# A change to a kernel

A Trainium2 kernel in Tile. Each change is traced through the code before it is run; then its result is given, and at the end why.

## The inputs

The reference program's inputs, by name, type and shape:

~~~text
x: float32 [1, 2048, 256]
ctx_2048: float32 [1, 1601, 512]
mask_S_fk1: float32 [2048]
mask_S_fk0: float32 [2048]
L0_xattn_Wq: float32 [256, 1024]
L0_xattn_Wk: float32 [512, 1024]
L0_xattn_Wv: float32 [512, 1024]
L0_xattn_Wo: float32 [1024, 256]
L0_xattn_bo: float32 [256]
L0_xattn_token_indices_A: int32 [2]
L0_xattn_token_indices_B: int32 [2]
L1_xattn_wq: float32 [256, 256]
L1_xattn_wk: float32 [512, 64]
L1_xattn_wv: float32 [512, 64]
L1_xattn_wo: float32 [256, 256]
L1_xattn_norm_w: float32 [256]
L2_xattn_Wq: float32 [256, 1024]
L2_xattn_Wk: float32 [512, 1024]
L2_xattn_Wv: float32 [512, 1024]
L2_xattn_Wo: float32 [1024, 256]
L2_xattn_bo: float32 [256]
L2_xattn_token_indices_A: int32 [2]
L2_xattn_token_indices_B: int32 [2]
L3_xattn_Wq: float32 [256, 1024]
L3_xattn_Wk: float32 [512, 1024]
L3_xattn_Wv: float32 [512, 1024]
L3_xattn_Wo: float32 [1024, 256]
L3_xattn_bo: float32 [256]
L3_xattn_token_indices_A: int32 [2]
L3_xattn_token_indices_B: int32 [2]
~~~

## The kernel

This version passes the check below. Parts that the changes do not touch are left out, as marked.

~~~python
from collections import deque
from contextlib import ExitStack
import concourse.bass as bass
import concourse.tile as tile
from concourse import mybir
from concourse.bass import ts
from concourse.masks import make_identity
from concourse._compat import with_exitstack
FP = mybir.dt.float32
BF = mybir.dt.bfloat16
I32 = mybir.dt.int32
AF = mybir.ActivationFunctionType
ALU = mybir.AluOpType
AX = mybir.AxisListType
PSUM = bass.MemoryType.PSUM
P = 128
QB = 512
SUPPRESS = 20.0
EPS = 1e-5
def spans(total, step):
    return [(a, min(step, total - a)) for a in range(0, total, step)]
@with_exitstack
def tile_cross_attention_stack(ctx: ExitStack, tc: tile.TileContext, t: dict, out: bass.AP):
    nc = tc.nc
    x, cond = t["x"], t["ctx_2048"]
    _, S, C = x.shape
    _, T, CT = cond.shape
    NQ = S // P
    NC = C // P
    NCT = CT // P
    NB = S // QB
    QT = QB // P
    TCH = spans(T, P)
    NT = len(TCH)
    TBK = spans(T, 512)
# ... lines 36 to 42 stand in the diff
    probs = ctx.enter_context(tc.tile_pool(name="probs", bufs=NP))
# ... lines 44 to 51 stand in the diff
    make_identity(nc, ident)
    ones = const.tile([P, P], FP, name="ones")
    nc.vector.memset(ones, 1.0)
    xs = const.tile([P, NB, NC, QB], FP, name="xs")
    x_rows = [probs.tile([P, QT, C], FP, name="p") for _ in range(NB)]
    for b in range(NB):
        nc.scalar.dma_start(
            out=x_rows[b], in_=x[0, ts(b, QB), :].rearrange("(n p) c -> p n c", p=P)
        )
    xT_dram = [dram.tile([NB, P, NC, QB], FP, name=f"xT{l}") for l in range(4)]
    ctxT_dram = dram.tile([P, NCT, T], FP, name="ctxT")
    NL = len(masked_names)
    NTOK = 4 * NL
    def token_numbers():
        idx = const.tile([P, NTOK], I32, name="tok_idx")
        for l, name in enumerate(masked_names):
            for s, which in ((0, "A"), (2, "B")):
                nc.sync.dma_start(
                    out=idx[:, 4 * l + s : 4 * l + s + 2],
                    in_=t[name + "token_indices_" + which]
                    .rearrange("(o s) -> o s", o=1).to_broadcast((P, 2)),
# ... lines 73 to 75 left out
        wrap = small.tile([P, NTOK], FP, name="wrap", bufs=1)
        nc.vector.tensor_scalar(wrap, tok, 0.0, float(T), ALU.is_lt, ALU.mult)
        nc.vector.tensor_tensor(tok, tok, wrap, ALU.add)
        return tok
    def key_order(tok):
        N = NT + NTAIL
        pos = probs.tile([P, N], FP, name="p")
        nc.gpsimd.iota(
            pos[:, :NT], pattern=[[P, NT]], base=0, channel_multiplier=1,
            allow_small_or_imprecise_dtypes=True,
        )
        nc.gpsimd.iota(
            pos[:, NT:], pattern=[[1, NTAIL]], base=TAIL, channel_multiplier=0,
# ... lines 89 to 95 left out
        before = probs.tile(square, FP, name="p")
# ... lines 97 to 103 left out
        keep = small.tile([P, NTOK], FP, name="keep", bufs=1)
        nc.vector.tensor_tensor(pair, across(tok), along(tok), ALU.is_equal)
        nc.vector.tensor_tensor(pair, pair, before, ALU.mult)
        nc.vector.tensor_reduce(first, pair, AX.X, ALU.max)
        nc.vector.tensor_scalar(first, first, 0.0, None, ALU.is_equal)
        nc.vector.scalar_tensor_tensor(first, tok, 0.0, first, ALU.is_ge, ALU.mult)
        nc.vector.scalar_tensor_tensor(first, tok, float(T), first, ALU.is_lt, ALU.mult)
        rank = const.tile([P, NTOK], FP, name="rank")
        nc.vector.tensor_tensor(pair, along(tok), across(tok), ALU.is_lt)
        nc.vector.tensor_tensor(pair, pair, along(first), ALU.mult)
        nc.vector.tensor_reduce(rank, pair, AX.X, ALU.add)
        count = small.tile([P, 1], FP, name="count", bufs=1)
        nc.vector.tensor_reduce(count, first, AX.X, ALU.add)
        where = small.tile([P, NTOK], FP, name="where", bufs=1)
        nc.vector.tensor_tensor(where, tok, rank, ALU.subtract)
        nc.vector.tensor_tensor(where, where, first, ALU.mult)
        nc.vector.tensor_scalar(keep, first, -4.0 * T, 4.0 * T, ALU.mult, ALU.add)
        nc.vector.tensor_tensor(where, where, keep, ALU.add)
        mine = small.tile([P, NTOK], FP, name="mine", bufs=1)
        nc.vector.tensor_tensor(mine, tok, first, ALU.mult)
        wide = [P, N, NTOK]
        def tokens_of(v):
            return v.rearrange("p (o j) -> p o j", o=1).to_broadcast(wide)
        def at_positions(v):
            return v.rearrange("p (n o) -> p n o", o=1).to_broadcast(wide)
        test = probs.tile(wide, FP, name="p")
        src = const.tile([P, N], FP, name="src")
        spec = probs.tile([P, N], FP, name="p")
        place = probs.tile([P, N], FP, name="p")
        nc.vector.tensor_tensor(test, at_positions(pos), tokens_of(where), ALU.is_ge)
        nc.vector.tensor_reduce(src, test, AX.X, ALU.add)
        nc.vector.tensor_tensor(src, src, pos, ALU.add)
        nc.vector.tensor_scalar(place, pos, count, float(T), ALU.add, ALU.subtract)
        nc.vector.scalar_tensor_tensor(src, place, 0.0, src, ALU.is_lt, ALU.mult)
        nc.vector.tensor_tensor(test, at_positions(place), tokens_of(rank), ALU.is_equal)
        nc.vector.tensor_tensor(test, test, tokens_of(mine), ALU.mult)
        nc.vector.tensor_reduce(spec, test, AX.X, ALU.add)
        nc.vector.tensor_tensor(src, src, spec, ALU.add)
        rows = const.tile([P, NT], I32, name="src_rows")
        nc.vector.tensor_copy(rows, src[:, :NT])
# ... lines 144 to 155 stand in the diff
        for c in range(4 * i, min(4 * i + 4, NT)):
            a, n = TCH[c]
            rows = probs.tile([P, CT], FP, name="p")
            nc.gpsimd.indirect_dma_start(
                out=rows[:n, :], out_offset=None, in_=cond[0],
                in_offset=bass.IndirectOffsetOnAxis(ap=src_rows[:n, c : c + 1], axis=0),
            )
            pt = ps_s.tile([P, NCT, P], FP, name="s")
            for k in range(NCT):
                nc.tensor.transpose(pt[:, k, :n], rows[:n, ts(k, P)], ident[:n, :n])
            for k, ct in zip(range(0, NCT, 2), tiles):
                to = ct[:, :, a - a0 : a - a0 + n]
                if k:
                    nc.vector.tensor_copy(to, pt[:, k : k + 2, :n])
                else:
                    nc.scalar.copy(to, pt[:, k : k + 2, :n])
        for k, ct in zip(range(0, NCT, 2), tiles):
            nc.sync.dma_start(out=ctxT_dram[:, k : k + 2, a0 : a0 + n0], in_=ct[:, :, :n0])
        return lambda k, b, m: tiles[k // 2][:, k % 2, b - a0 : b - a0 + m]
    MX, RA, RB, RE = 0, 3, 6, 9
    HALVES = (0, 64)
    max_keys = const.tile([P, P], BF, name="max_keys")
    tail_keys = [const.tile([P, NTAIL], BF, name=f"tail_keys{l}") for l in range(NL)]
    max_cols = const.tile([P, QT, P], FP, name="max_cols")
    bias_rows = const.tile([P, S], BF, name="bias_rows")
    def three_parts(src, shape, put):
        rest = src
        for i in range(2):
            part = small.tile([P, *shape], BF, name=f"part{i}")
            nc.vector.tensor_copy(part, rest)
            nc.vector.tensor_copy(put(i), part)
            less = small.tile([P, *shape], FP, name=f"less{i}")
            nc.vector.tensor_tensor(less, rest, part, ALU.subtract)
            rest = less
        nc.vector.tensor_copy(put(2), rest)
    def token_rows():
        masks = probs.tile([P, 2, NQ], FP, name="p")
        with nc.allow_non_contiguous_dma(reason="2048 values of a mask, once"):
# ... lines 194 to 213 left out
            pt = ps_m.tile([P, QT, P], FP, name="pm")
# ... lines 215 to 221 left out
        for l in range(NL):
            marks = probs.tile([P, 2, NTAIL], FP, name="p")
            for to, j in ((0, 0), (1, 2)):
                nc.vector.tensor_scalar(
                    marks[:, to, :], src_tail, tok[:, 4 * l + j : 4 * l + j + 1], None,
                    ALU.is_equal,
                )
                nc.vector.scalar_tensor_tensor(
                    marks[:, to, :], src_tail, tok[:, 4 * l + j + 1 : 4 * l + j + 2],
                    marks[:, to, :], ALU.is_equal, ALU.max,
# ... lines 232 to 234 left out
            nc.vector.tensor_scalar(tail_keys[l], only, row_of[:, 1:2], row_of[:, 0:1], ALU.mult, ALU.add)
            nc.vector.scalar_tensor_tensor(
                tail_keys[l], marks[:, 1, :], row_of[:, 2:3], tail_keys[l], ALU.mult, ALU.add
            )
    bo_of = []
    with nc.allow_non_contiguous_dma(reason="columns of 256 values"):
        for name in masked_names:
            bo_of.append(const.tile([P, NC], FP, name="bo_" + name))
            nc.gpsimd.dma_start(out=bo_of[-1], in_=t[name + "bo"].rearrange("(k p) -> p k", p=P))
    normw = const.tile([P, NC], FP, name="normw")
    with nc.allow_non_contiguous_dma(reason="one column of 256 values"):
# ... lines 246 to 249 left out
    for h, r in enumerate(HALVES):
        nc.gpsimd.tensor_copy(den_rows[:, h : h + 1], ident[:, r + 16 : r + 17])
        nc.gpsimd.memset(one_row[r : r + RA, :], 1.0)
    class Block:
        pass
    class Masked:
        BLOCKS, HEADS = 8, 2
        SUBS = [(0, 1)]
        def __init__(self, l):
            self.l, self.name = l, masked_names[l]
        def load(self, n):
            u = Block()
# ... lines 262 to 269 stand in the diff
                    in_=t[self.name + w][:, ts(n, P)].rearrange("(k p) f -> p k f", p=P),
                )
            return u
        def load_wo(self, u):
            u.wo = weights.tile([P, C], FP, name="wo")
            nc.sync.dma_start(out=u.wo, in_=t[self.name + "Wo"][ts(u.n, P), :])
        def wo(self, u, sub):
            return u.wo
        def key_groups(self, u, slices):
            def keys(i, k0, k1):
                a, n = TBK[i]
                if u.kT is None:
                    u.kT = heads.tile([P, T], FP, name="kT")
                if k0 == 0:
                    u.pk = ps_m.tile([P, 512], FP, name="pm")
                ct = slices["k", i]
                for k in range(k0, k1):
                    nc.tensor.matmul(
                        u.pk[:, :n], u.wk[:, k, :], ct(k, a, n),
                        start=(k == 0), stop=(k == NCT - 1),
                    )
                if k1 == NCT:
                    nc.scalar.copy(u.kT[:, a : a + n], u.pk[:, :n])
            def values(c, c0, c1):
                if u.v is None:
                    u.v = heads.tile([P, NT, P], FP, name="v")
                if c == c0:
                    u.pv = ps_m.tile([P, 2, P], FP, name="pm")
                a, m = TCH[c]
                ct = slices["v", c0]
                for k in range(NCT):
                    nc.tensor.matmul(
                        u.pv[:m, c - c0, :], ct(k, a, m), u.wv[:, k, :],
                        start=(k == 0), stop=(k == NCT - 1),
# ... lines 304 to 306 left out
            return self.projections(keys, values)
# ... lines 308 to 325 left out
        def unit_groups(self, unit):
            xt = unit.transposed_x()
            def queries(k):
                if k == 0:
                    unit.pq = ps_m.tile([P, QB], FP, name="pm")
                nc.tensor.matmul(
                    unit.pq, unit.u.wq[:, k, :], xt[:, k, :], start=(k == 0), stop=(k == NC - 1)
                )
                if k == NC - 1:
                    unit.q = heads.tile([P, QB], FP, name="q")
                    nc.scalar.mul(unit.q, unit.pq, 64 ** -0.5)
            return [[lambda k=k: queries(k) for k in range(NC)]]
    class Grouped:
# ... lines 339 to 341 left out
        OWN = 32
        ka = vs = None
        Q_PARTS = (0, 0, 0, 1, 1, 1, 2, 2)
        K_PARTS = (0, 1, 2, 0, 1, 2, 0, 1)
        def stackers(self, kind, parts):
            both = [const.tile([P, 4, 8, 16], BF, name=f"{kind}{x}") for x in "ab"]
            for x in both:
                nc.gpsimd.memset(x, 0.0)
            for j, part in enumerate(parts):
                half = 0 if part == 0 else 64
                nc.gpsimd.tensor_copy(
                    both[part // 2][:, :, j, :],
                    ident[:, half : half + 64].rearrange("p (h d) -> p h d", d=16),
                )
            return both
        def load(self, n):
            u = Block()
            u.layer, u.n = self, n
            u.kT = u.v = None
            if n == 0:
                self.sel_q = self.stackers("sel_q", self.Q_PARTS)
                self.sel_k = self.stackers("sel_k", self.K_PARTS)
                self.last_q = const.tile([P, 2, P], BF, name="last_q")
                self.last_k = const.tile([P, 4, P], BF, name="last_k")
                nc.gpsimd.memset(self.last_q, 0.0)
                nc.gpsimd.memset(self.last_k, 0.0)
                for h, r in enumerate(HALVES):
                    to = slice(r + self.OWN, r + self.OWN + 16)
                    for i in range(2):
                        j = 64 + 16 * self.SUBS[i][h]
                        nc.gpsimd.tensor_copy(self.last_q[:, i, to], ident[:, j : j + 16])
# ... lines 373 to 380 stand in the diff
                        in_=t[self.name + "wk"].rearrange("(k p) f -> p k f", p=P),
                    )
                nc.sync.dma_start(
                    out=self.wv, in_=t[self.name + "wv"].rearrange("(k p) f -> p k f", p=P)
                )
            u.wq = weights.tile([P, NC, 2, 64], FP, name="wq")
            for half in range(2):
                nc.sync.dma_start(
                    out=u.wq[:, :, half, :],
                    in_=t[self.name + "wq"][:, ts(n, 64)].rearrange("(k p) f -> p k f", p=P),
                )
            return u
        def load_wo(self, u):
            u.wo_of = weights.tile([P, 2, C], FP, name="wo")
            nc.gpsimd.memset(u.wo_of, 0.0)
            for i in range(2):
                for h, r in enumerate(HALVES):
                    j = 64 * u.n + 16 * self.SUBS[i][h]
                    nc.sync.dma_start(
                        out=u.wo_of[r : r + 16, i, :], in_=t[self.name + "wo"][j : j + 16, :]
                    )
        def wo(self, u, sub):
            return u.wo_of[:, sub, :]
        def split(self, src, a, b, scale):
            top = slice(64, P)
            nc.scalar.mul(a, src, scale)
            rest = work.tile([P, 512], FP, name="rest", bufs=1)
            less = rest[top, : src.shape[1]]
            nc.vector.scalar_tensor_tensor(
                less, src[top], scale, a[top], ALU.mult, ALU.subtract
            )
            nc.vector.tensor_copy(a[top], less)
            nc.vector.tensor_tensor(b[top], less, a[top], ALU.subtract)
        def stack(self, dst, sel, j, a, b):
            n = a.shape[1]
            ps = ps_m.tile([P, 512], FP, name="pm")
# ... lines 417 to 424 left out
        def key_groups(self, u, slices):
# ... lines 426 to 434 left out
            def keys(i, k0, k1):
                a, n = TBK[i]
                if self.ka is None:
                    self.ka = heads.tile([P, T], BF, name="ka", bufs=1)
                    self.kb = heads.tile([P, T], BF, name="kb", bufs=1)
                if k0 == 0:
                    u.pk = ps_m.tile([P, 512], FP, name="pm")
                ct = slices["k", i]
# ... lines 443 to 457 left out
                ps = ps_m.tile([P, 512], FP, name="pm")
# ... lines 459 to 465 left out
            def values(c, c0, c1):
                if self.vs is None:
                    self.vs = heads.tile([P, NT, 64], FP, name="vs", bufs=1)
                if c == c0:
                    u.pv = ps_m.tile([P, 2, 64], FP, name="pm")
                a, m = TCH[c]
                ct = slices["v", c0]
                for k in range(NCT):
                    nc.tensor.matmul(
                        u.pv[:m, c - c0, :], ct(k, a, m), self.wv[:, k, :],
                        start=(k == 0), stop=(k == NCT - 1),
# ... lines 477 to 479 left out
            def spread():
                begin_values()
                for r in HALVES:
                    for c0, n, m in ((0, NT - 1, P), (NT - 1, 1, TCH[-1][1])):
                        nc.gpsimd.tensor_copy(
                            u.v[:m, c0 : c0 + n, r : r + 16],
                            self.vs[:m, c0 : c0 + n, ts(u.n, 16)],
                        )
            first, second = Masked.projections(keys, values) if u.n == 0 else ([], [])
            for a, n in TBK:
                first.append((None, [lambda a=a, n=n: stacked(a, n)]))
                first.append((None, [lambda a=a, n=n: last(a, n)]))
            second.append((None, [spread]))
            return first, second
        def unit_groups(self, unit):
            u = unit.u
            found = []
            if unit.sub == 0:
                xt = unit.transposed_x()
                def queries(k):
                    if k == 0:
                        unit.pq = ps_m.tile([P, QB], FP, name="pm")
                    nc.tensor.matmul(
                        unit.pq, u.wq[:, k].rearrange("p h d -> p (h d)"), xt[:, k, :],
                        start=(k == 0), stop=(k == NC - 1),
                    )
                    if k == NC - 1:
                        u.qab = heads.tile([P, 2, QB], BF, name="q")
                        self.split(unit.pq, u.qab[:, 0, :], u.qab[:, 1, :], 16 ** -0.5)
# ... lines 509 to 515 stand in the diff
            def last():
                ps = ps_m.tile([P, QB], FP, name="pm")
# ... lines 518 to 524 stand in the diff
    def first_x(b):
        pt = ps_s.tile([P, NC, QB], FP, name="s")
        for k in range(NC):
            for q in range(QT):
                nc.tensor.transpose(pt[:, k, ts(q, P)], x_rows[b][:, q, ts(k, P)], ident)
        nc.scalar.copy(xs[:, b, 0, :], pt[:, 0, :])
# ... lines 531 to 541 stand in the diff
                nc.tensor.matmul(
                    pt, ones, held["x"][:, k, :], start=(k == 0), stop=(k == NC - 1)
                )
            held["rms"] = work.tile([P, QB], FP, name="rest", bufs=1)
            nc.vector.tensor_scalar(held["rms"], pt, 1.0 / C, EPS, ALU.mult, ALU.add)
            nc.scalar.activation(held["rms"], held["rms"], AF.Sqrt)
        def divide(q):
            part = ts(q, P)
            by = held["rms"][:, part]
            nc.vector.reciprocal(by, by)
            for k in range(NC):
                nc.vector.scalar_tensor_tensor(
                    held["x"][:, k, part], xs[:, b, k, part], normw[:, k : k + 1], by,
                    ALU.mult, ALU.mult,
# ... lines 556 to 561 stand in the diff
        for q in range(QT):
            for k in range(NC):
                nc.tensor.transpose(pt[:, q, ts(k, P)], xs[:, b, k, ts(q, P)], ident)
        rows = work.tile([P, QT, C], FP, name="ct", bufs=3)
        half = QT // 2
        nc.scalar.copy(rows[:, :half, :], pt[:, :half, :])
        nc.vector.tensor_copy(rows[:, half:, :], pt[:, half:, :])
        for q0 in (0, half):
            nc.sync.dma_start(
                out=out[0, b * QB + q0 * P : b * QB + (q0 + half) * P, :].rearrange(
                    "(n p) c -> p n c", p=P
# ... lines 573 to 578 stand in the diff
            self.layer = u.layer
            self.pair = self.layer.SUBS[sub]
            self.masked = isinstance(self.layer, Masked)
            self.p = [None] * NT
        @staticmethod
        def rows(h):
            return slice(64 * h, 64 * h + 64)
# ... lines 586 to 599 stand in the diff
            for h in range(2):
                r = self.rows(h)
                nc.tensor.matmul(
                    s[:m, h, :], self.u.kT[r, a : a + m], self.q[r, :],
                    start=True, stop=(a != TAIL),
                )
            if a == TAIL:
                for h in range(2):
                    r = self.rows(h)
                    nc.tensor.matmul(
                        s[:m, h, :], tail_keys[self.layer.l][r, :], bias_rows[r, ts(self.b, QB)],
                        start=False, stop=True,
                    )
            p = self.p[c] = probs.tile([P, 2, QB], FP, name="p")
            nc.scalar.copy(p[:m], s[:m])
            if c == 1:
                self.top = work.tile([P, 2, QB], FP, name="top", bufs=1)
# ... lines 617 to 626 stand in the diff
                todo = [(q, *TBK[k], 0)]
            else:
                todo = [(q, TAIL, NTAIL, q * NTAIL) for q in range(QT)]
            for q, a, n, at in todo:
                for h in range(2):
                    nc.tensor.matmul(
                        s[:, h, at : at + n], self.q8[:, h, ts(q, P)], self.u.k8[:, a : a + n],
                        start=True, stop=True,
                    )
            if i < full:
                nc.vector.tensor_reduce(self.top[:, :, q, k : k + 1], s, AX.X, ALU.max)
            else:
                nc.vector.tensor_reduce(
                    self.top[:, :, :, NK - 1],
                    s[:, :, : QT * NTAIL].rearrange("p h (q k) -> p h q k", k=NTAIL),
                    AX.X, ALU.max,
                )
        def maxima(self):
            ntop = self.ntop = small.tile([P, 2, QT], FP, name="ntop")
            if self.masked:
                pt = ps_s.tile([P, 2, QT, P], FP, name="s")
                for h in range(2):
# ... lines 649 to 668 stand in the diff
            rows = pt.rearrange("p a b -> p (a b)")
            for r in HALVES:
                nc.vector.tensor_copy(self.max_rows[r : r + RA, :], rows[r : r + RA, :])
# ... lines 672 to 679 stand in the diff
                p = self.p[c]
                nc.scalar.activation(p[:m], p[:m], AF.Exp)
                if c == 1:
                    self.sums = work.tile([P, 2, QB], FP, name="sums")
                    nc.gpsimd.tensor_tensor(self.sums, self.p[0], p, ALU.add)
# ... lines 685 to 691 stand in the diff
                )
            for h in range(2):
                r = self.rows(h)
                nc.tensor.matmul(
                    s[:m, h, :], u.k9[r, a : a + m], self.max_rows[r, :], start=False, stop=True
                )
            p = self.p[c] = probs.tile([P, 2, QB], FP, name="p")
            nc.scalar.activation(p[:m], s[:m], AF.Exp)
        def values(self, c):
            u = self.u
            _, m = TCH[c]
            if c == 0:
                self.po = ps_o.tile([P, QB], FP, name="po")
            for h in range(2):
                r = self.rows(h)
                nc.tensor.matmul(
                    self.po[r, :], u.v[:m, c, r], self.p[c][:m, h, :],
                    start=(c == 0), stop=(c == NT - 1),
                )
            if c == NT - 1:
                self.oT = work.tile([P, QB], FP, name="oT", bufs=1)
                nc.scalar.copy(self.oT, self.po)
        @property
        def last(self):
            return self.sub == len(self.layer.SUBS) - 1
        def denominators(self):
            rden = self.rden = small.tile([P, 2, QT], FP, name="rden")
            if self.masked:
                pt = ps_s.tile([P, 2, QT, P], FP, name="s")
                for h in range(2):
                    for q in range(QT):
                        nc.tensor.transpose(pt[:, h, q, :], self.sums[:, h, ts(q, P)], ident)
                nc.vector.tensor_reduce(rden, pt, AX.X, ALU.add)
                nc.vector.reciprocal(rden, rden)
            else:
                pd = ps_m.tile([P, QT, 2], FP, name="pm")
                for q in range(QT):
                    nc.tensor.matmul(
# ... lines 730 to 752 stand in the diff
                nc.vector.scalar_tensor_tensor(to, py, bo, to, ALU.add, ALU.add)
# ... lines 754 to 762 stand in the diff
    src_rows, src_tail = key_order(tok)
    def run(group):
        for piece in group:
            piece()
    units = []
    for i, (l, n) in enumerate(blocks):
        for b in range(NB):
            for sub in range(len(layers[l].SUBS)):
                units.append((i, b, sub))
    of = {}
    def unit_of(k):
        if k not in of:
            i, b, sub = units[k]
            of[k] = Unit(blocks[i][0], made[blocks[i]], b, sub)
        return of[k]
    for b in range(NB):
        first_x(b)
        keep(0, b)
        if b == 0:
            for group in layers[0].unit_groups(unit_of(0)):
                run(group)
    slices = {}
    first, second = layers[0].key_groups(made[0, 0], slices)
    for i in range(NK):
        ct = first_context_slice(i)
        a, n = TBK[i]
        for (kind, j, at, _), group in first + second:
            if a <= at < a + n:
                slices[kind, j] = ct
                run(group)
    layers[0].load_wo(made[0, 0])
    class Pieces:
        def __init__(self):
            self.now, self.urgent, self.fill, self.later = deque(), deque(), deque(), deque()
            self.credit = 0.0
        def pop(self):
# ... lines 799 to 812 stand in the diff
            for queue in queues:
                while queue:
                    run(queue.popleft())
        def left(self):
            queues = (self.urgent, self.fill, self.later)
            return len(self.now) + sum(len(g) for queue in queues for g in queue)
    pieces = Pieces()
    def start_block(i):
        if i + 1 == len(blocks):
            return
# ... lines 823 to 848 stand in the diff
        second[-1][0] = head
        grouped = i and not isinstance(layers[blocks[i - 1][0]], Masked)
        (pieces.later if grouped else pieces.fill).extend(first)
        pieces.later.extend(second)
    def after(k):
        i, b, _ = units[k]
        l, n = blocks[i]
        if n + 1 < layers[l].BLOCKS or not of[k].last:
            return []
        if l + 1 == len(layers):
            return [[lambda: rows_out(b)]]
# ... lines 860 to 869 stand in the diff
        scoring = unit_of(ka) if ka < len(units) else None
        exping = of[kb] if 0 <= kb < len(units) else None
        valuing = of[kv] if 0 <= kv < len(units) else None
        if scoring and ca == 0:
            pieces.flush(pieces.urgent)
            i, b, sub = units[ka]
# ... lines 876 to 918 stand in the diff
    last = {}
    order = mybir.DependencyInfo(mybir.DependencyClass.NoSync, mybir.DependencyReason.DATA)
    for ins in nc.cur_bb.bb.instructions:
        if ins.engine in (nc.tensor.engine, nc.scalar.engine, nc.vector.engine):
            if ins.engine in last:
                tc.add_manual_dep(ins, last[ins.engine].name, order, reason="written order")
            last[ins.engine] = ins
_PARTS = {
    "L0_xattn_": ["Wq", "Wk", "Wv", "Wo", "bo", "token_indices_A", "token_indices_B"],
    "L1_xattn_": ["wq", "wk", "wv", "wo", "norm_w"],
    "L2_xattn_": ["Wq", "Wk", "Wv", "Wo", "bo", "token_indices_A", "token_indices_B"],
# ... lines 930 to 932 left out
def kernel(**inputs):
# ... lines 934 to 940 left out
    for name in _INS:
        a = _np.ascontiguousarray(inputs[name])
        arrays[f"in_{name}_dram"] = a
        aps[name] = nc.dram_tensor(
            f"in_{name}_dram", a.shape, _mybir.dt.from_np(a.dtype), kind="ExternalInput"
        ).ap()
    shape = arrays["in_x_dram"].shape
    out = nc.dram_tensor("out_0_dram", shape, _mybir.dt.float32, kind="ExternalOutput").ap()
# ... lines 949 to 952 left out
~~~

## The check

Each version is built for the chip and then run in the instruction-level simulator with its race detector on. The run must end, and the outputs must be finite and agree with the reference within bounds. A version can fail by a data race, a semaphore race, a deadlock, NaN or inf, wrong values, a read of memory that it has not written, or a refusal by the build. The simulator fills memory that was never written with NaN and refuses most reads of bytes that still belong to an earlier tile. Tile gives a tile its slot at its first write; tiles of one tag take their slots in the order in which the code first writes them, while other ready work may be reordered; a deadlock over slots is found when the kernel is built.

## Change 1, to the kernel above

~~~diff
--- before.py
+++ after.py
@@ -36,7 +36,7 @@
     NK = len(TBK)
     TAIL, NTAIL = TBK[-1]
     masked_names = ["L0_xattn_", "L2_xattn_", "L3_xattn_"]
-    NP = 17
+    NP = 19
     const = ctx.enter_context(tc.tile_pool(name="const", bufs=1))
     weights = ctx.enter_context(tc.tile_pool(name="weights", bufs=2))
     heads = ctx.enter_context(tc.tile_pool(name="heads", bufs=2))
@@ -44,8 +44,7 @@
     work = ctx.enter_context(tc.tile_pool(name="work", bufs=2))
     small = ctx.enter_context(tc.tile_pool(name="small", bufs=2))
     dram = ctx.enter_context(tc.tile_pool(name="dram", bufs=1, space=bass.MemoryType.DRAM))
-    ps_s = ctx.enter_context(tc.tile_pool(name="ps_s", bufs=2, space=PSUM))
-    ps_b = ctx.enter_context(tc.tile_pool(name="ps_b", bufs=1, space=PSUM))
+    ps_s = ctx.enter_context(tc.tile_pool(name="ps_s", bufs=3, space=PSUM))
     ps_o = ctx.enter_context(tc.tile_pool(name="ps_o", bufs=1, space=PSUM))
     ps_m = ctx.enter_context(tc.tile_pool(name="ps_m", bufs=1, space=PSUM))
     ident = const.tile([P, P], FP, name="ident")
@@ -144,12 +143,12 @@
         return rows, src[:, NT:]
     def context_slice(a, n):
         step = NCT if n <= 256 else NCT // 2
-        tiles = []
-        for k in range(0, NCT, step):
-            ct = work.tile([P, step, 2 * QB // step], FP, name="ct", bufs=3)
+        tiles = {}
+        def load(k):
+            tiles[k] = ct = work.tile([P, step, 2 * QB // step], FP, name="ct", bufs=3)
             nc.sync.dma_start(out=ct[:, :, :n], in_=ctxT_dram[:, k : k + step, a : a + n])
-            tiles.append(ct)
-        return lambda k, b, m: tiles[k // step][:, k % step, b - a : b - a + m]
+        loads = [lambda k=k: load(k) for k in range(0, NCT, step)]
+        return lambda k, b, m: tiles[k - k % step][:, k % step, b - a : b - a + m], loads
     def first_context_slice(i):
         tiles = [probs.tile([P, 2, 512], FP, name="p") for _ in range(NCT // 2)]
         a0, n0 = TBK[i]
@@ -262,8 +261,8 @@
             u.layer, u.n = self, n
             u.kT = u.v = None
             u.wq = weights.tile([P, NC, P], FP, name="wq")
-            u.wk = weights.tile([P, NCT, P], FP, name="wk")
-            u.wv = weights.tile([P, NCT, P], FP, name="wv")
+            u.wk = weights.tile([P, NCT, P], FP, name="wk", bufs=1)
+            u.wv = weights.tile([P, NCT, P], FP, name="wv", bufs=1)
             for to, w in ((u.wq, "Wq"), (u.wk, "Wk"), (u.wv, "Wv")):
                 nc.sync.dma_start(
                     out=to,
@@ -373,8 +372,8 @@
                     for g in range(4):
                         j = 64 + 16 * g
                         nc.gpsimd.tensor_copy(self.last_k[:, g, to], ident[:, j : j + 16])
-                self.wk = weights.tile([P, NCT, 2, 64], FP, name="wk")
-                self.wv = weights.tile([P, NCT, 64], FP, name="wv")
+                self.wk = weights.tile([P, NCT, 2, 64], FP, name="wk", bufs=1)
+                self.wv = weights.tile([P, NCT, 64], FP, name="wv", bufs=1)
                 for half in range(2):
                     nc.sync.dma_start(
                         out=self.wk[:, :, half, :],
@@ -509,7 +508,7 @@
                 found.append([lambda k=k: queries(k) for k in range(NC)])
             def stacked(h):
                 if h == 0:
-                    unit.q8 = work.tile([P, 2, QB], BF, name="q8", bufs=3)
+                    unit.q8 = work.tile([P, 2, QB], BF, name="q8", bufs=2)
                 self.stack(
                     unit.q8[:, h, :], self.sel_q, unit.pair[h], u.qab[:, 0, :], u.qab[:, 1, :]
                 )
@@ -518,7 +517,7 @@
                 nc.tensor.matmul(
                     ps, self.last_q[64:, unit.sub, :], u.qab[64:, 1, :], start=True, stop=True
                 )
-                unit.max_rows = work.tile([P, QB], BF, name="max_rows", bufs=3)
+                unit.max_rows = work.tile([P, QB], BF, name="max_rows", bufs=2)
                 nc.scalar.copy(unit.max_rows, ps)
             return found + [[lambda: stacked(0)], [lambda: stacked(1)], [last]]
     layers = [Masked(0), Grouped(), Masked(1), Masked(2)]
@@ -531,11 +530,13 @@
         nc.vector.tensor_copy(xs[:, b, 1, :], pt[:, 1, :])
     def keep(l, b):
         nc.sync.dma_start(out=xT_dram[l][b], in_=xs[:, b])
+        return True
     def normalize(l, b):
         held = {}
         def squares():
-            held["x"] = work.tile([P, NC, QB], FP, name="xT")
+            held["x"] = work.tile([P, NC, QB], FP, name="xT", bufs=1)
             nc.scalar.activation(held["x"], xs[:, b], AF.Square)
+            return True
         def rms():
             pt = ps_m.tile([P, QB], FP, name="pm")
             for k in range(NC):
@@ -556,6 +557,7 @@
                 )
             if q == QT - 1:
                 nc.sync.dma_start(out=xT_dram[l][b], in_=held["x"])
+            return True
         return [[squares], [rms], *([lambda q=q: divide(q)] for q in range(QT))]
     def rows_out(b):
         pt = ps_s.tile([P, QT, C], FP, name="s")
@@ -573,6 +575,13 @@
                 ),
                 in_=rows[:, q0 : q0 + half, :],
             )
+    def on_all_partitions(cols, to):
+        rows = dram.tile([2, P, QT], FP, name="cols", bufs=4)
+        with nc.allow_non_contiguous_dma(reason="1024 values, four at a time"):
+            nc.sync.dma_start(out=rows.rearrange("h p q -> p h q"), in_=cols)
+        for tile_, heads_ in to:
+            src = rows[heads_].rearrange("(o h) p q -> o (h p q)", o=1)
+            nc.sync.dma_start(out=tile_, in_=src.to_broadcast(tile_.shape))
     class Unit:
         def __init__(self, l, u, b, sub):
             self.l, self.u, self.b, self.sub = l, u, b, sub
@@ -586,14 +595,14 @@
         def transposed_x(self):
             if self.masked and self.u.n == 0:
                 return xs[:, self.b]
-            xt = work.tile([P, NC, QB], FP, name="xT")
+            xt = work.tile([P, NC, QB], FP, name="xT", bufs=1)
             nc.sync.dma_start(out=xt, in_=xT_dram[self.l][self.b])
             return xt
-        def scores(self, c, spare):
+        def scores(self, c):
             if self.masked:
                 self.masked_scores(c)
             else:
-                self.grouped_scores(c, spare)
+                self.grouped_scores(c)
         def masked_scores(self, c):
             a, m = TCH[c]
             s = ps_s.tile([P, 2, QB], FP, name="s")
@@ -617,10 +626,10 @@
                 nc.vector.tensor_tensor(self.top, s, self.p[0], ALU.max)
             elif c:
                 nc.vector.tensor_tensor(self.top[:m], s[:m], self.top[:m], ALU.max)
-        def grouped_scores(self, i, spare):
+        def grouped_scores(self, i):
             if i == 0:
                 self.top = small.tile([P, 2, QT, NK], FP, name="row_top")
-            s = spare()
+            s = ps_s.tile([P, 2, QB], FP, name="s")
             full = QT * (NK - 1)
             if i < full:
                 q, k = divmod(i, NK - 1)
@@ -649,20 +658,14 @@
                     for q in range(QT):
                         nc.tensor.transpose(pt[:, h, q, :], self.top[:, h, ts(q, P)], ident)
                 nc.vector.tensor_reduce(ntop, pt, AX.X, ALU.max, negate=True)
+                less = work.tile([P, 2, P, QT], FP, name="less")
+                on_all_partitions(ntop, [(less.rearrange("n h p q -> n (h p q)"), slice(0, 2))])
+                self.less = less.rearrange("n h p q -> n h q p")
             else:
                 nc.vector.tensor_reduce(ntop, self.top, AX.X, ALU.max, negate=True)
                 by_half = max_cols.rearrange("p q (h c) -> p h q c", h=2)
                 three_parts(ntop, [2, QT], lambda i: by_half[:, :, :, MX + i])
-        def maxima_spread(self):
-            if self.masked:
-                self.less = ps_b.tile([P, 2, QB], FP, name="b")
-                for h in range(2):
-                    for q in range(QT):
-                        nc.tensor.transpose(
-                            self.less[:, h, ts(q, P)],
-                            self.ntop[:, h, q : q + 1].to_broadcast((P, P)), ident,
-                        )
-                return
+        def maxima_rows(self):
             pt = ps_s.tile([P, QT, P], FP, name="s")
             for q in range(QT):
                 nc.tensor.transpose(pt[:, q, :], max_cols[:, q, :], ident)
@@ -672,8 +675,9 @@
         def subtract(self, c):
             if self.masked:
                 m = TCH[c][1]
-                nc.vector.tensor_tensor(self.p[c][:m], self.p[c][:m], self.less[:m], ALU.add)
-        def exp(self, c, spare):
+                p = self.p[c][:m].rearrange("n h (q p) -> n h q p", p=P)
+                nc.vector.tensor_tensor(p, p, self.less[:m], ALU.add)
+        def exp(self, c):
             u = self.u
             a, m = TCH[c]
             if self.masked:
@@ -685,7 +689,7 @@
                 elif c:
                     nc.gpsimd.tensor_tensor(self.sums[:m], self.sums[:m], p[:m], ALU.add)
                 return
-            s = spare()
+            s = ps_s.tile([P, 2, QB], FP, name="s")
             for h in range(2):
                 nc.tensor.matmul(
                     s[:m, h, :], u.k8[:, a : a + m], self.q8[:, h, :], start=True, stop=False
@@ -730,23 +734,20 @@
                         pd[:, q, :], self.oT[:, ts(q, P)], den_rows, start=True, stop=True
                     )
                 nc.vector.reciprocal(rden, pd.rearrange("p q h -> p h q"))
-            self.by = work.tile([P, QT, 2, 64], FP, name="by", bufs=1)
-            nc.gpsimd.tensor_copy(
-                self.by,
-                rden.rearrange("p h (q o) -> p q h o", o=1).to_broadcast((P, QT, 2, 64)),
+            by = work.tile([P, P, QT], FP, name="by", bufs=1)
+            on_all_partitions(
+                rden,
+                [(by[self.rows(h)].rearrange("r p q -> r (p q)"), slice(h, h + 1)) for h in range(2)],
             )
+            self.by = by.rearrange("r p q -> r q p")
         def divide(self):
-            pr = ps_m.tile([P, QB], FP, name="pm")
-            for q in range(QT):
-                nc.tensor.transpose(
-                    pr[:, ts(q, P)], self.by[:, q].rearrange("p h o -> p (h o)"), ident
-                )
-            self.o = work.tile([P, QB], FP, name="o", bufs=1)
-            nc.vector.tensor_tensor(self.o, pr, self.oT, ALU.mult)
+            oT = self.oT.rearrange("r (q p) -> r q p", p=P)
+            nc.vector.tensor_tensor(oT, oT, self.by, ALU.mult)
+            return True
         def project(self, k):
             py = ps_m.tile([P, QB], FP, name="pm")
             wo = self.layer.wo(self.u, self.sub)
-            nc.tensor.matmul(py, wo[:, ts(k, P)], self.o, start=True, stop=True)
+            nc.tensor.matmul(py, wo[:, ts(k, P)], self.oT, start=True, stop=True)
             to = xs[:, self.b, k, :]
             if self.masked and self.u.n == self.layer.BLOCKS - 1:
                 bo = bo_of[self.layer.l][:, k : k + 1]
@@ -754,9 +755,7 @@
             else:
                 nc.vector.tensor_tensor(to, py, to, ALU.add)
         def finish_groups(self):
-            return [[self.denominators], [self.divide]] + [
-                [lambda k=k: self.project(k)] for k in range(NC)
-            ]
+            return [[self.divide]] + [[lambda k=k: self.project(k)] for k in range(NC)]
     blocks = [(l, n) for l, layer in enumerate(layers) for n in range(layer.BLOCKS)]
     tok = token_numbers()
     made = {(0, 0): layers[0].load(0)}
@@ -799,14 +798,14 @@
             if not self.now:
                 queue = self.urgent or self.fill
                 if not queue:
-                    return
+                    return False
                 self.now.extend(queue.popleft())
-            self.now.popleft()()
+            return self.now.popleft()()
         def step(self, share):
             self.credit = min(self.credit + share, 2.0)
             while self.credit >= 1.0:
-                self.pop()
-                self.credit -= 1.0
+                if not self.pop():
+                    self.credit -= 1.0
         def flush(self, *queues):
             while self.now:
                 self.now.popleft()()
@@ -823,26 +822,25 @@
         l, n = blocks[i + 1]
         layer = layers[l]
         nxt = made[l, n] = layer.load(n)
-        slices = {}
-        ahead = deque()
-        def load(name):
-            if name in ahead:
-                ahead.remove(name)
-                kind, c, a, width = name
-                slices[kind, c] = context_slice(a, width)
+        slices, loads = {}, deque()
         def with_loads(queue):
             found = []
             for name, group in queue:
                 if name:
-                    ahead.append(name)
-                def head(name=name, piece=group[0]):
-                    load(name)
-                    if name and ahead:
-                        load(ahead[0])
-                    piece()
-                found.append([head, *group[1:]])
+                    kind, c, a, width = name
+                    slices[kind, c], tiles = context_slice(a, width)
+                    loads.extend(tiles)
+                    each = len(group) // len(tiles)
+                    def read(j, piece, each=each):
+                        piece()
+                        if (j + 1) % each == 0 and loads:
+                            loads.popleft()()
+                    group = [lambda j=j, piece=piece, r=read: r(j, piece) for j, piece in enumerate(group)]
+                found.append(list(group))
             return found
         first, second = map(with_loads, layer.key_groups(nxt, slices))
+        for _ in range(min(3, len(loads))):
+            loads.popleft()()
         def head(piece=second[-1][0]):
             layer.load_wo(nxt)
             piece()
@@ -860,10 +858,10 @@
         if isinstance(layers[l + 1], Masked):
             return [[lambda: keep(l + 1, b)]]
         return normalize(l + 1, b)
-    DELAY, LAG = 2, 1
+    DELAY, LAG = 4, 1
     N = len(units) * NT
-    turn = 0
-    for step in range(N + NT + DELAY + LAG):
+    due = {}
+    for step in range(N + NT + DELAY + LAG + 8):
         ka, ca = divmod(step, NT)
         kb, cb = divmod(step - NT - DELAY, NT)
         kv, cv = divmod(step - NT - DELAY - LAG, NT)
@@ -876,43 +874,37 @@
             if b == 0 and sub == 0:
                 pieces.flush(pieces.fill, pieces.later)
                 start_block(i)
-        three = not (scoring and scoring.masked) and not (exping and exping.masked)
-        def spare():
-            nonlocal turn
-            turn += 1
-            if three and turn % 3 == 0:
-                return ps_b.tile([P, 2, QB], FP, name="b")
-            return ps_s.tile([P, 2, QB], FP, name="s")
-        top = of[ka - 1] if ka and ca < 2 and ka - 1 < len(units) else None
+        top = of[ka - 1] if 0 < ka <= len(units) else None
         if step == 3:
             pieces.flush()
             token_rows()
         if exping:
             exping.subtract(cb)
         if scoring:
-            scoring.scores(ca, spare)
+            scoring.scores(ca)
         if exping:
-            exping.exp(cb, spare)
+            exping.exp(cb)
         if top and ca == 0:
             top.maxima()
         if valuing:
             valuing.values(cv)
-        if top and ca == 1:
-            top.maxima_spread()
+        if top and ca == 2 and not top.masked:
+            top.maxima_rows()
         if scoring and ca == 2 and ka + 1 < len(units):
             ahead = unit_of(ka + 1)
-            pieces.urgent.extend(ahead.layer.unit_groups(ahead))
+            due.setdefault(step + 2, []).extend(ahead.layer.unit_groups(ahead))
         if valuing and cv == NT - 1:
-            pieces.urgent.extend(valuing.finish_groups())
-            pieces.urgent.extend(after(kv))
+            due.setdefault(step + 2, []).append([valuing.denominators])
+            due.setdefault(step + 6, []).extend(valuing.finish_groups() + after(kv))
+        pieces.urgent.extend(due.pop(step, ()))
         if scoring and ca == 4 and units[ka - 1][:1] == units[ka][:1] != units[ka - 2][:1]:
             pieces.fill.extend(pieces.later)
             pieces.later.clear()
-        if scoring and not (top and top.masked):
+        if scoring and not (top and top.masked and ca == 0):
             i, b, sub = units[ka]
             after_this = sum(u[0] == i for u in units[ka + 1 : ka + 8])
-            steps = NT - ca + (NT - 2) * after_this
-            pieces.step(max(1.0, (pieces.left() + 6 * after_this) / steps))
+            steps = NT - ca + (NT - 1) * after_this
+            pieces.step((pieces.left() + 5 * after_this) / steps)
         elif not scoring:
             pieces.step(1.0)
     pieces.flush(pieces.urgent)
~~~

### Trace

1. Hunks in order.
- `NP` 17 to 19: slots of `probs` tag `p`.
- `ps_b` is gone and `ps_s` goes from 2 to 3 slots.
- `context_slice` returns a reader and a list of deferred loads, tag `ct`, bufs 3.
- `wk`, `wv`: bufs 2 to 1, in both classes.
- `q8`, `max_rows`: bufs 3 to 2.
- `keep`, `squares`, `divide` return True; `xT` goes to bufs 1.
- `on_all_partitions`: DRAM tag `cols` (bufs 4), out and back by sync DMA.
- `scores` and `exp` lose `spare`; all their tiles come from `ps_s`.
- Masked maxima now go through DRAM into SBUF `less`. `maxima_spread` becomes `maxima_rows`, at `ca == 2`.
- `by` is filled by DMA, `divide` works in place on `oT`, and tile `o` is gone.
- `finish_groups` loses `denominators`, which is queued separately.
- `Pieces.pop` returns a value; `step` charges for pieces that return something false.
- `start_block` deals loads out by count. `DELAY` 2 to 4; a `due` dictionary; 8 more steps.

2. Sizes. The old `NP` fits one live `p` per step from `scores` to `values`: NT + DELAY + LAG + 1 = 17 gives NT = 13. The new count is 13 + 4 + 1 + 1 = 19, equal to the new `NP`. With 13 chunks, NK = 4 and `full` = 12, so grouped items run 0..12.

3. PSUM. An `s` tile [P, 2, 512] fp32 is 4 KiB, two banks. Three of them make 6 banks, plus `po` 1 and `pm` 1, which is 8. PSUM has 8 banks of 2 KiB per partition, as the Trainium skill states in "PSUM — Partial Sum Buffer". It fits.

4. SBUF per partition. `p` +8 KiB and `less` +8 KiB. `wk` -4, `wv` -4, `xT` -4, `q8` -2, `max_rows` -1, `o` -2. `by` stays at 2 KiB. The net is -1 KiB, so space does not refuse the build.

5. Are the new operands legal? `rows[heads_]` with `slice(0, 2)` becomes [1, 1024], broadcast to [P, 1024], the shape of `less` flattened. With `slice(h, h + 1)` it is [1, 512] against a 64-row view of `by`. DRAM is written as h, p, q, so `by` and `less` come back p-major, and both are re-viewed as q p before use. The DRAM write and reads are tracked through one tile. `tensor_tensor(oT, oT, self.by)` has both inputs starting at partition 0. All of this holds.

6. Single `wk` slot. `start_block(i)` runs after `flush(fill, later)`, so every key and value matmul of block i is already written when `layer.load` writes the next `wk`. The DMA waits only on earlier matmuls. Closed by that flush.

7. Deferred `ct` loads. Three are written at once, and each later one follows the last piece that reads the oldest. A 512-wide key slice uses step 4 and two tiles, keyed 0 and 4; `tiles[k - k % step]` finds them. The exact group lengths come from `projections`, whose lines are left out. `rows_out` shares `ct`, but it runs only for the last block, when `start_block` has returned without loads. No cycle appears.

8. Single `xT` slot. Queries of unit k+1 become due at ca 4 of unit k, while `normalize` becomes due at ca 10. `urgent` is a FIFO and is flushed at ca 0, so the uses do not interleave. Is `xT_dram[1][0]` written before its read? The values of the b = 0 unit U end at 13U + 30, which is ca 4 of U+2. Normalization is due at ca 10 and flushed at ca 0 of U+3. The read for the first grouped unit is written at ca 2 of unit U+NB-1, which works for NB = 4. With NB = 2 the old schedule would already have read it before any write.

9. `later` and `v`. Values of a block's last unit K end at 13K + 30, which is 17 steps after the next block's start and so ca 4 of its second unit. `valuing.values(cv)` comes before the `ca == 4` extension in the same step. The second pool slot is therefore available in written order.

10. `q8` with two slots: how many are live? Take consecutive grouped units k-1, k, k+1. `exp(c)` of k-1 runs when step - 13 - 4 = 13(k-1) + c, so step = 13k + 4 + c. c = 0 falls at ca 4 of unit k, c = 8 at ca 12, c = 9 at ca 0 of unit k+1, and c = 12 at ca 3 of unit k+1. Each reads `self.q8[:, h, :]` in a matmul. `grouped_scores(0)` of unit k+1, at its ca 0, reads `q8(k+1)`. `q8(k)` is still held for its own exps, which start at ca 4 of unit k+1. So `q8(k-1)`, `q8(k)` and `q8(k+1)` are needed together at ca 0..3, against `bufs=2`.

11. Can the scheduler get around it? `q8(k+1)` is first written by `stacked(0)`, due from ca 4 of unit k and forced out by `pieces.flush(pieces.urgent)` at ca 0 of unit k+1. Its slot belongs to `q8(k-1)`, whose last readers are the `exp` matmuls of c = 9..12. Those are written after `scoring.scores(ca)` at ca 0, which needs `q8(k+1)`.
The closing loop of the kernel adds "written order" dependencies between successive instructions of TensorE, and of ScalarE and VectorE as well. The scores matmul of k+1 therefore has to precede `exp(12)` of k-1 on TensorE, and it waits on the write, which waits on the slot, which waits on `exp(12)`. The cycle is closed whichever engine copies inside `stack` (those lines are left out).

12. Does it really arise? It takes three grouped units in succession. `Grouped` has more than one sub per b: `last_q` and `wo_of` have two, and `unit.sub == 0` guards the queries. With at least two b's and several blocks, many occur. `max_rows` has the same span: `last` writes it in unit k with `nc.scalar.copy`, and the `exp` matmuls of k-1 read theirs until ca 3 of unit k+1. That is a second, independent cycle. Masked units use neither tag.

13. Weighing. Banks, bytes, `p` slots and DRAM layouts come out right. The two tags cut to two slots are each one short, for every schedule the added order allows. The failure does not depend on timing, and a slot deadlock is found when the kernel is built, before any value is computed. The forecast is a deadlock over `q8` (and `max_rows`) among the grouped units.

Verdict before the run: it deadlocks (chance of passing: 4 in 100).

### Result

The version deadlocked.

~~~text
DeadlockException: Deadlock detected!
Tile wk_15620 (needed by I-15623, InstDMACopy from kernel.py::267) is waiting for a slot of tag 'wk' (without tag= or offset=, a tile's tag is its name) of pool 'weights' (bufs=1); all of that tag's slots are held by wk_13616.
Tile wo_9279 (needed by I-9280, InstMemset from kernel.py::394) is waiting for a slot of tag 'wo' (without tag= or offset=, a tile's tag is its name) of pool 'weights' (bufs=2); all of that tag's slots are held by wo_6751, wo_7808.
Tile wq_9739 (needed by I-9740, InstDMACopy from kernel.py::387) is waiting for a slot of tag 'wq' (without tag= or offset=, a tile's tag is its name) of pool 'weights' (bufs=2); all of that tag's slots are held by wq_6804, wq_7822.
Tile ct_14164 (needed by I-14165, InstDMACopy from kernel.py::149) is waiting for a slot of tag 'ct' (without tag= or offset=, a tile's tag is its name) of pool 'work' (bufs=3); all of that tag's slots are held by ct_13621, ct_13623, ct_13625.
Tile wv_15621 (needed by I-15624, InstDMACopy from kernel.py::267) is waiting for a slot of tag 'wv' (without tag= or offset=, a tile's tag is its name) of pool 'weights' (bufs=1); all of that tag's slots are held by wv_13617.
Tile v_11669 (needed by I-11670, InstMemset from kernel.py::431) is waiting for a slot of tag 'v' (without tag= or offset=, a tile's tag is its name) of pool 'heads' (bufs=2); all of that tag's slots are held by v_7814, v_9285.
Tile q8_8186 (needed by I-8190, InstTensorCopy from kernel.py::423) is waiting for a slot of tag 'q8' (without tag= or offset=, a tile's tag is its name) of pool 'work' (bufs=2); all of that tag's slots are held by q8_7633, q8_7903.
Tile pm_8217 (needed by I-8218, InstMatmult from kernel.py::416) is waiting for a slot of tag 'pm' (without tag= or offset=, a tile's tag is its name) of pool 'ps_m' (bufs=1); all of that tag's slots are held by pm_8187.
[cut]
~~~

## Trying a fix

Steps 10 to 12 found this fault. The message's q8_8186 waits for a slot of 'q8' in pool 'work' (bufs=2), held by q8_7633 and q8_7903: the third grouped unit. The printed message is cut; `max_rows` has the same three-unit span, so both tags need three slots.

~~~diff
--- before.py
+++ after.py
@@ -509,5 +509,5 @@
             def stacked(h):
                 if h == 0:
-                    unit.q8 = work.tile([P, 2, QB], BF, name="q8", bufs=2)
+                    unit.q8 = work.tile([P, 2, QB], BF, name="q8", bufs=3)
                 self.stack(
                     unit.q8[:, h, :], self.sel_q, unit.pair[h], u.qab[:, 0, :], u.qab[:, 1, :]
@@ -518,5 +518,5 @@
                     ps, self.last_q[64:, unit.sub, :], u.qab[64:, 1, :], start=True, stop=True
                 )
-                unit.max_rows = work.tile([P, QB], BF, name="max_rows", bufs=2)
+                unit.max_rows = work.tile([P, QB], BF, name="max_rows", bufs=3)
                 nc.scalar.copy(unit.max_rows, ps)
             return found + [[lambda: stacked(0)], [lambda: stacked(1)], [last]]
~~~

With three slots, the fourth unit's pieces come due at `ca == 4`, after the oldest unit's last `exp` at ca 3, so both cycles open. The patch adds 3 KiB per partition. The `ct` shape implies NCT = 4, so `wk` and `wv` saved only 2 KiB each, and the total ends about 6 KiB above the passing kernel. A rough sum stays just under the 208 KiB usable. Space is the main risk, then a slot fault hidden so far. Chance of passing: 70 in 100.

The patched version passed the check.

The run confirms that three slots for both tags let the build order the program, and that the outputs agree; it was not run on a chip. The patch cures the fault and gives up only the 3 KiB saved by that cut. `q8` was not restored alone, so the run does not show that the `max_rows` hunk is needed. The pass shows that SBUF fits, not the rough sum. `ct` proves NCT at most 4, not "NCT = 4".

## Why change 1 failed

A slot is freed only after its tile's last use, here its last reader, and an added order on an engine cannot be passed; the rule comes from the code and the message. Before the change, `DELAY` = 2 already put the oldest unit's last `exp` at ca 1 of unit k+1, so three tiles were needed then too. `bufs=3` on both tags protected these lines; the cut to two, not the longer delay, set the fault off.

On a chip. The build stops while the instructions are being ordered, so no program exists and nothing reaches a chip.

The trace in hindsight. The deciding steps that hold are 10 and 11. `exp(12)` of unit k-1 is at 13k + 16, ca 3 of unit k+1. PSUM uses 6 + 1 + 1 = 8 banks.

TensorE already stopped at a `stack` matmul on `pm`, before the scores matmul that step 11 used; that is the same cycle.

Step 4 is wrong on space. A `ct` tile is `2 * QB // step` wide: for a 512-wide slice it must hold 512 columns, so `step`, there `NCT // 2`, is at most 2; for a 256-wide slice it must hold 256, so `step`, there NCT, is at most 4. `wk` and `wv` then save at most 2 KiB each, and the net is at least +3 KiB, not -1. Step 13's claim that the bytes come out right rests on that false sum; the patched run shows that the space suffices. For the same reason step 7's "step 4 and two tiles, keyed 0 and 4" is false: with NCT = 4 the step is 2 and the keys are 0 and 2.

The patched version keeps single `wk`, `wv` and `xT` and the deferred `ct` loads, and it passes, which settles the doubts in steps 6 to 9. The `max_rows` cycle of step 12 was not run alone. Step 7 rested on left-out `projections` and step 12 on unprinted `SUBS`.

To carry over. When a change lengthens the delay between a tile's first write and its last reader, or cuts that tag's `bufs`, write both as step numbers and count the tiles live when the next one is forced out. Count the next one too. If added dependencies keep its first write, or work that waits for it, ahead of the last reader of the tile whose slot it needs, any count above `bufs` closes a cycle.
